# A change to a kernel

A Trainium2 kernel in Tile for eight cores. Each change is traced through the code before it is run; then its result is given, and at the end why.

## The reference

~~~python
import numpy as np
import jax
import jax.numpy as jnp
def _softmax(x, axis=-1):
    return jax.nn.softmax(x, axis=axis)
def _gelu(x):
    return jax.nn.gelu(x, approximate=True)
def _silu(x):
    return jax.nn.silu(x)
def _sigmoid(x):
    return jax.nn.sigmoid(x)
def _layernorm(x, axis=-1, eps=1e-05):
    m = jnp.mean(x, axis=axis, keepdims=True)
    v = jnp.var(x, axis=axis, keepdims=True)
    return (x - m) / jnp.sqrt(v + eps)
def _scatter_add(tgt, idx, src, axis=0):
    return tgt.at[idx].add(src)
def _segment_sum(src, seg, n):
    return jax.ops.segment_sum(src, seg, n)
kernel_name = 'mk_seq_postln_d1_jaxref_r4_20a0b9'
def setup_float32(seed: int=0):
    np.random.seed(seed)
    _w = jnp.asarray
    def _L0_attn_setup():
        import jax, jax.numpy as jnp
        import numpy as np
        HIDDEN = 512
        KEY = 512
        EPS = 1e-05
        key = jax.random.key(0)
        k1, k2, k3 = jax.random.split(key, 3)
        B, S = (4, 512)
        x = jax.random.normal(k1, (B, S, HIDDEN), dtype=jnp.float32)
        bq = 1.0 / np.sqrt(HIDDEN)
        qkv = jax.random.uniform(k2, (HIDDEN, KEY * 3), minval=-bq, maxval=bq, dtype=jnp.float32)
        bo = 1.0 / np.sqrt(KEY)
        o_proj = jax.random.uniform(k3, (KEY, HIDDEN), minval=-bo, maxval=bo, dtype=jnp.float32)
        gamma = jnp.ones((HIDDEN,), dtype=jnp.float32)
        beta = jnp.zeros((HIDDEN,), dtype=jnp.float32)
        return {'x': x, 'qkv': qkv, 'o_proj': o_proj, 'gamma': gamma, 'beta': beta}
    _L0_attn_in = _L0_attn_setup()
    def _L0_ffn_setup():
        import jax, jax.numpy as jnp
        import numpy as np
        TOP_K = 2
        key = jax.random.key(0)
        ks = jax.random.split(key, 5)
        B, S, D, INTER, E = (4, 512, 512, 512, 8)
        x = jax.random.normal(ks[0], (B, S, D), dtype=jnp.float32)
        w1 = jax.random.normal(ks[1], (INTER, D), dtype=jnp.float32) * (1.0 / np.sqrt(D))
        w3 = jax.random.normal(ks[2], (INTER, INTER), dtype=jnp.float32) * (1.0 / np.sqrt(INTER))
        w2 = jax.random.normal(ks[3], (D, INTER), dtype=jnp.float32) * (1.0 / np.sqrt(INTER))
        wr = jax.random.normal(ks[4], (E, D), dtype=jnp.float32) * (1.0 / np.sqrt(D))
        return {'x': x, 'w1': w1, 'w3': w3, 'w2': w2, 'wr': wr}
    _L0_ffn_in = _L0_ffn_setup()
    _d = {'L0_attn_x': _L0_attn_in['x'], 'L0_attn_qkv': _L0_attn_in['qkv'], 'L0_attn_o_proj': _L0_attn_in['o_proj'], 'L0_attn_gamma': _L0_attn_in['gamma'], 'L0_attn_beta': _L0_attn_in['beta'], 'L0_ffn_w1': _L0_ffn_in['w1'], 'L0_ffn_w3': _L0_ffn_in['w3'], 'L0_ffn_w2': _L0_ffn_in['w2'], 'L0_ffn_wr': _L0_ffn_in['wr']}
    _x0 = _d['L0_attn_x']
    _d['L0_attn_x'] = jax.random.normal(jax.random.fold_in(jax.random.key(0), 1), (4, 2048, 512), dtype=_x0.dtype)
    del _x0
    return _d
def reference_float32(L0_attn_x, L0_attn_qkv, L0_attn_o_proj, L0_attn_gamma, L0_attn_beta, L0_ffn_w1, L0_ffn_w3, L0_ffn_w2, L0_ffn_wr):
    def _L0_attn_ref(x, qkv, o_proj, gamma, beta):
        import jax, jax.numpy as jnp
        import numpy as np
        HIDDEN = 512
        KEY = 512
        EPS = 1e-05
        residual = x
        mu = jnp.mean(x, axis=-1, keepdims=True)
        var = jnp.mean((x - mu) ** 2, axis=-1, keepdims=True)
        x_norm = (x - mu) / jnp.sqrt(var + EPS) * gamma + beta
        q = x_norm @ qkv[:, :KEY]
        k = x_norm @ qkv[:, KEY:2 * KEY]
        v = x_norm @ qkv[:, 2 * KEY:]
        scale = 1.0 / jnp.sqrt(jnp.float32(KEY))
        scores = jnp.einsum('bsk,btk->bst', q, k) * scale
        S_len = x.shape[1]
        causal = jnp.tril(jnp.ones((S_len, S_len), dtype=bool))
        scores = jnp.where(causal[None], scores, -jnp.inf)
        attn = jax.nn.softmax(scores, axis=-1)
        out = attn @ v
        out = out @ o_proj
        return out + residual
    def _L0_ffn_ref(x, w1, w3, w2, wr):
        import jax, jax.numpy as jnp
        import numpy as np
        TOP_K = 2
        B, S, D = x.shape
        xr = x.reshape(-1, D)
        route_probs = jax.nn.softmax(xr @ wr.T, axis=-1)
        routes_k, indices_k = jax.lax.top_k(route_probs, TOP_K)
        gates = routes_k / jnp.sum(routes_k, axis=-1, keepdims=True)
        h = jax.nn.silu(xr @ w1.T)
        h = jax.nn.silu(h @ w3.T)
        h = h @ w2.T
        out = jnp.zeros_like(xr)
        for k in range(TOP_K):
            out = out.at[indices_k[:, k]].add(gates[:, k:k + 1] * h)
        return out.reshape(B, S, D)
    x = L0_attn_x
    x = _layernorm(x + _L0_attn_ref(x, L0_attn_qkv, L0_attn_o_proj, L0_attn_gamma, L0_attn_beta), axis=-1)
    x = _layernorm(x + _L0_ffn_ref(x, L0_ffn_w1, L0_ffn_w3, L0_ffn_w2, L0_ffn_wr), axis=-1)
    return x
_drawn_inputs = setup_float32
def setup_float32(seed=0):
    import zlib
    import numpy as np
    out = dict(_drawn_inputs(seed))
    spreads = {'L0_attn_gamma': (1.0, 0.6), 'L0_attn_beta': (0.0, 0.504)}
    factors = {'L0_attn_qkv': 3.067, 'L0_attn_o_proj': 2.912, 'L0_ffn_w1': 8.0, 'L0_ffn_wr': 8.0}
    for name, (base, spread) in spreads.items():
        noise = np.random.default_rng([zlib.crc32(name.encode()), seed]).standard_normal(out[name].shape)
        drawn = base * np.exp(spread * noise) if base else spread * noise
        out[name] = jnp.asarray(drawn.astype(out[name].dtype))
    for name, factor in factors.items():
        out[name] = (out[name] * factor).astype(out[name].dtype)
    return out
def setup_inputs():
    return {k: jnp.asarray(v).astype(jnp.bfloat16) for k, v in setup_float32(0).items()}
def reference(**inputs):
    out = reference_float32(**{k: v.astype(jnp.float32) for k, v in inputs.items()})
    return jax.tree.map(lambda v: v.astype(jnp.bfloat16), out)
~~~

## The kernel

This version passes the check below.

~~~python
import math
from contextlib import ExitStack
import numpy as np
import concourse.bass as bass
from concourse import masks, mybir
from concourse.libnrt import get_dma_mask_from_physical, logical_to_physical_core_id
F32 = mybir.dt.float32
BF16 = mybir.dt.bfloat16
ACT = mybir.ActivationFunctionType
ALU = mybir.AluOpType
AX = mybir.AxisListType
ENG = mybir.EngineType
P = 128
NS = 8
EPS = 1e-5
NEG = -1e30
CHIP = [list(range(8))]
def input_shard_spec():
    blk = ("hbm", ("core_a", "core_b"))
    return {
        "L0_attn_x": (("core_a", "core_b"), None, None),
        "L0_attn_o_proj": (None, "hbm"),
        "L0_ffn_w1": blk,
        "L0_ffn_w3": blk,
        "L0_ffn_w2": blk,
    }
def _mask_table():
    t = np.zeros((2, P, 4 * P), np.float32)
    s = np.arange(P)
    t[:, :, 2 * P:3 * P] = np.where(s[None, :] <= s[:, None], 0.0, NEG)
    t[0, :, 3 * P:] = NEG
    return t
def kernel(tc, ins, outs):
    nc = tc.nc
    out = outs[0]
    x = ins["L0_attn_x"]
    qkv, wo = ins["L0_attn_qkv"], ins["L0_attn_o_proj"]
    gam, bet = ins["L0_attn_gamma"], ins["L0_attn_beta"]
    w1, w3, w2, wr = (ins["L0_ffn_" + n] for n in ("w1", "w3", "w2", "wr"))
    isq = 1.0 / math.sqrt(512.0)
    table = nc.inline_tensor(_mask_table(), name="mask_table")
    with ExitStack() as st:
        const = st.enter_context(tc.sbuf_pool(name="const", bufs=1))
        wk = st.enter_context(tc.sbuf_pool(name="wk", bufs=2))
        sm = st.enter_context(tc.sbuf_pool(name="sm", bufs=8))
        wo_ = st.enter_context(tc.sbuf_pool(name="wo_", bufs=4))
        dr = st.enter_context(tc.tile_pool(name="dr", bufs=1, space=bass.MemoryType.DRAM))
        ps_s = st.enter_context(tc.psum_pool(name="ps_s", bufs=4))
        ps_t = st.enter_context(tc.psum_pool(name="ps_t", bufs=2))
        ps_m = st.enter_context(tc.psum_pool(name="ps_m", bufs=2))
        ident = const.tile([P, P], BF16, name="ident")
        masks.make_identity(nc, ident[:])
        pid_sp = nc.sync.partition_id()
        par_sp = pid_sp % 2
        pid_pool = nc.gpsimd.partition_id()
        nhalf = const.tile([P, 4], F32, name="nhalf")
        nc.gpsimd.memset(nhalf[:], -0.5)
        wqb = const.tile([P, 512], BF16, name="wqb")
        nc.sync.dma_start(wqb[:], qkv.rearrange("(k p) n -> k p n", p=P)[bass.ds(pid_sp // 2, 1), :, 0:512]
                            .rearrange("o p n -> p (o n)"))
        wkb = const.tile([P, 2, 512], BF16, name="wkb")
        nc.sync.dma_start(wkb[:], qkv.rearrange("(h b p) n -> h p b n", h=2, p=P)[bass.ds(par_sp, 1), :, :, 512:1024]
                          .rearrange("o p b n -> p (o b) n"))
        xs = const.tile([P, 16, 512], BF16, name="xs")
        xr = x[0].rearrange("(j two q) f -> two q j f", two=2, q=P)
        xd = xs[:].rearrange("p (j two) f -> p two j f", two=2)
        def xload(w, j0, n):
            sel = par_sp if w == 0 else 1 - par_sp
            nc.sync.dma_start(xd[:, w, j0:j0 + n, :],
                              xr[bass.ds(sel, 1), :, j0:j0 + n, :].rearrange("o q j f -> q (o j) f"))
        xload(0, 0, 1)
        xload(1, 0, 1)
        xload(0, 1, 1)
        xload(1, 1, 1)
        xload(0, 2, 1)
        xload(1, 2, 1)
        wvn = const.tile([P, 512], BF16, name="wvn")
        nc.gpsimd.dma_start(wvn[:], qkv.rearrange("(b p) n -> b p n", p=P)[bass.ds(pid_pool // 2, 1), :, 1024:1536]
                            .rearrange("o p n -> p (o n)"))
        g4 = const.tile([P, 4], BF16, name="g4")
        b4 = const.tile([P, 4], BF16, name="b4")
        nc.gpsimd.dma_start(g4[:], gam.rearrange("(b p) -> p b", p=P))
        nc.gpsimd.dma_start(b4[:], bet.rearrange("(b p) -> p b", p=P))
        mask = const.tile([P, 4 * P], BF16, name="mask")
        nc.gpsimd.dma_start(mask[:], table[bass.ds(pid_pool % 2, 1)].rearrange("o p f -> p (o f)"))
        won = const.tile([P, 4, 256], BF16, name="won")
        nc.sync.dma_start(won[:], wo.rearrange("(b p) n -> p b n", p=P))
        wn = const.tile([P, 3, 2, P], BF16, name="wn")
        for k, w in enumerate((w1, w3, w2)):
            nc.sync.dma_start(wn[:, k], w.rearrange("(b p) n -> p b n", p=P))
        wrs = const.tile([8, 512], BF16, name="wrs")
        iota8 = const.tile([P, 8], F32, name="iota8")
        nc.gpsimd.iota(iota8[:], [[1, 8]], base=0, channel_multiplier=0,
                       allow_small_or_imprecise_dtypes=True)
        frecv = const.tile([P, 8, 32], F32, name="frecv")
        gf = const.tile([P, 4], F32, name="gf")
        wqT = const.tile([P, 4, P], BF16, name="wqT")
        wkT = [const.tile([P, 2, 256], BF16, name="wkT%d" % i) for i in range(2)]
        msh = const.tile([P, 256], BF16, name="msh")
        mall = const.tile([P, 8, 256], BF16, name="mall")
        mm = const.tile([P, 4, 512], BF16, name="mm")
        csb = const.tile([P, 4], F32, name="csb")
        zs = const.tile([P, 16, 512], BF16, name="zs")
        zT = const.tile([P, 4, 2048], BF16, name="zT")
        yT = const.tile([P, 4, 1024], BF16, name="yT")
        wsh = const.tile([P, 4, 256], BF16, name="wsh")
        wall = const.tile([P, 8, 4, 256], BF16, name="wall")
        wvT = const.tile([P, 4, P], BF16, name="wvT")
        bbc = const.tile([P, 4, P], BF16, name="bbc")
        bo = const.tile([P, 512], F32, name="bo")
        xb = const.tile([P, NS, 512], F32, name="xb")
        x1 = const.tile([P, NS, 512], BF16, name="x1")
        x1T = const.tile([P, 4, NS * P], BF16, name="x1T")
        ot = const.tile([P, NS, 512], BF16, name="ot")
        wrT = const.tile([P, 4, 8], BF16, name="wrT")
        gate = const.tile([P, NS, 8], BF16, name="gate")
        lgs = const.tile([P, NS, 8], F32, name="lgs")
        h1 = const.tile([P, 4, NS * P], BF16, name="h1")
        recv = dr.tile([NS, 7, P, 512], BF16, name="recv")
        def wfull(k, b):
            return wall[:, 2 * b:2 * b + 2, k, :]
        def wcols(k, b, c):
            return wall[:, 2 * b + c // 2, k, (c % 2) * P:(c % 2 + 1) * P]
        def m_block(between):
            pt = ps_t.tile([P, 4, P], BF16, name="pt")
            for v in range(4):
                nc.tensor.transpose(pt[:, v, :], wqb[:, v * P:(v + 1) * P], ident[:])
            nc.vector.tensor_copy(wqT[:], pt[:])
            for h in range(2):
                pt = ps_s.tile([P, 2, 2, P], BF16, name="s")
                for v in range(2):
                    for b in range(2):
                        nc.tensor.transpose(pt[:, v, b, :], wkb[:, b, (2 * h + v) * P:(2 * h + v + 1) * P], ident[:])
                if h == 0:
                    nc.scalar.copy(wkT[h][:], pt[:].rearrange("p v b q -> p v (b q)"))
                else:
                    between()
                    nc.vector.tensor_copy(wkT[h][:], pt[:].rearrange("p v b q -> p v (b q)"))
            pm = ps_m.tile([P, 256], F32, name="pm")
            for v in range(4):
                nc.tensor.matmul(pm[:], lhsT=wqT[:, v, :], rhs=wkT[v // 2][:, v % 2, :], start=v == 0, stop=v == 3)
            nc.scalar.mul(msh[:], pm[:], isq)
        def fold_c():
            pc = ps_s.tile([P, 4], F32, name="s")
            for j in range(4):
                for i in range(4):
                    nc.tensor.matmul(pc[:, j:j + 1], lhsT=mall[:, 2 * i + j // 2, (j % 2) * P:(j % 2 + 1) * P],
                                     rhs=b4[:, i:i + 1], start=i == 0, stop=i == 3)
            nc.vector.tensor_tensor(csb[:], pc[:], gf[:], ALU.mult)
        def fold_m():
            for i in range(4):
                src = mall[:, 2 * i:2 * i + 2, :].rearrange("p h c -> p (h c)")
                nc.vector.tensor_scalar(mm[:, i, :], src, gf[:, i:i + 1], None, ALU.mult)
        def prep_blocks():
            pt = ps_t.tile([P, 4, P], BF16, name="pt")
            for v in range(4):
                nc.tensor.transpose(pt[:, v, :], wvn[:, v * P:(v + 1) * P], ident[:])
            nc.scalar.copy(wvT[:], pt[:])
            pt = ps_t.tile([P, 3, 2, P], BF16, name="pt")
            for k in range(3):
                for b in range(2):
                    nc.tensor.transpose(pt[:, k, b, :], wn[:, k, b, :], ident[:])
            nc.scalar.copy(wsh[:, 1:4, :], pt[:].rearrange("p k b q -> p k (b q)"))
        def prep_wvo():
            pw = ps_m.tile([P, 256], F32, name="pm")
            for v in range(4):
                nc.tensor.matmul(pw[:], lhsT=wvT[:, v, :], rhs=won[:, v, :], start=v == 0, stop=v == 3)
            nc.scalar.copy(wsh[:, 0, :], pw[:])
        mvs = {}
        def bn(mv, k, t):
            stt = sm.tile([P, 6], F32, name="stt")
            nc.vector.bn_stats(stt[:], xs[:, t, :])
            nc.vector.bn_aggr(mv[:, k, :], stt[:])
        def rsqrt(mv, n):
            rs = sm.tile([P, n], F32, name="rs")
            nc.gpsimd.tensor_scalar(rs[:], mv[:, :, 1], EPS, None, ALU.add)
            nc.gpsimd.tensor_tensor(rs[:], rs[:], nhalf[:, 0:n], ALU.pow)
            return rs
        def ln_stats(g):
            mv = sm.tile([P, 2, 2], F32, name="mv")
            for t in range(2):
                bn(mv, t, 2 * g + t)
            mvs[g] = (mv, rsqrt(mv, 2))
        def ln_z(g, eng=nc.vector):
            mv, rs = mvs[g]
            for t in range(2):
                eng.tensor_scalar(zs[:, 2 * g + t, :], xs[:, 2 * g + t, :], mv[:, t, 0:1], rs[:, t:t + 1],
                                        ALU.subtract, ALU.mult)
        def double(j):
            nc.gpsimd.tensor_scalar(xb[:, j, :], xs[:, 2 * j, :], 2.0, None, ALU.mult)
        def residual(j):
            nc.gpsimd.tensor_tensor(xb[:, j, :], xb[:, j, :], bo[:], ALU.add)
        def z_transpose(j, copy=nc.scalar.copy):
            pt = ps_t.tile([P, 4, 2, P], BF16, name="pt")
            for t in range(2):
                for b in range(4):
                    nc.tensor.transpose(pt[:, b, t, :], zs[:, 2 * j + t, b * P:(b + 1) * P], ident[:])
            copy(zT[:, :, j * 256:(j + 1) * 256], pt[:].rearrange("p b t q -> p b (t q)"))
        def yproj(j0, n):
            for jb in range(4):
                py = ps_s.tile([P, n * P], F32, name="s")
                for i in range(4):
                    rhs = zT[:, i, j0 * 256:(j0 + n) * 256].rearrange("p (j w q) -> p j w q", w=2, q=P)[:, :, 0, :]
                    nc.tensor.matmul(py[:], lhsT=mm[:, i, jb * P:(jb + 1) * P], rhs=rhs, start=i == 0, stop=i == 3)
                nc.scalar.activation(yT[:, jb, j0 * P:(j0 + n) * P], py[:], ACT.Identity,
                                     scale=gf[:, jb:jb + 1], bias=csb[:, jb:jb + 1])
        S = {}
        def scores(j, then=lambda: None):
            nk = (2 * j + 2) * P
            nch = (nk + 511) // 512
            mx = sm.tile([P, 4], F32, name="mx")
            ss = []
            for c in range(nch):
                lo, hi = c * 512, min(nk, c * 512 + 512)
                s = ps_s.tile([P, 512], F32, name="s")
                last = c == nch - 1
                for b in range(4):
                    nc.tensor.matmul(s[:, 0:hi - lo], lhsT=yT[:, b, j * P:(j + 1) * P], rhs=zT[:, b, lo:hi],
                                     start=b == 0, stop=b == 3)
                if last:
                    n = hi - lo
                    nc.vector.tensor_tensor_reduce(s[:, 0:n], s[:, 0:n], mask[:, 512 - n:512], 1.0, -3e38,
                                                   ALU.add, ALU.max, mx[:, c:c + 1])
                else:
                    nc.vector.reduce_max(mx[:, c:c + 1], s[:, 0:hi - lo], axis=AX.X)
                ss.append((s, lo, hi))
                if c == 0:
                    then()
            S[j] = dict(ss=ss, mx=mx, nch=nch)
        def expo(j):
            d = S[j]
            nch = d["nch"]
            nm = sm.tile([P, 1], F32, name="nm")
            nc.vector.tensor_reduce(nm[:], d["mx"][:, 0:nch], axis=AX.X, op=ALU.max, negate=True)
            pr = wk.tile([P, 2048], BF16, name="pr")
            l4 = sm.tile([P, 4], F32, name="l4")
            for c, (s, lo, hi) in enumerate(d["ss"]):
                nc.scalar.activation(pr[:, lo:hi], s[:, 0:hi - lo], ACT.Exp, bias=nm[:], scale=1.0,
                                     accum_out=l4[:, c:c + 1])
            d.update(pr=pr, l4=l4)
        def ptrans(j):
            d = S[j]
            prT = wk.tile([P, 16, P], BF16, name="prT")
            nt = 2 * j + 2
            for t0 in range(0, nt, 8):
                n = min(8, nt - t0)
                pt = ps_t.tile([P, 8, P], BF16, name="pt")
                for t in range(n):
                    nc.tensor.transpose(pt[:, t, :], d["pr"][:, (t0 + t) * P:(t0 + t + 1) * P], ident[:])
                if t0 == 0:
                    nc.vector.tensor_copy(prT[:, t0:t0 + n, :], pt[:, 0:n, :])
                else:
                    nc.scalar.copy(prT[:, t0:t0 + n, :], pt[:, 0:n, :])
            d["prT"] = prT
        def av(j):
            d = S[j]
            nt = 2 * j + 2
            po = ps_m.tile([P, 4, P], F32, name="pm")
            for b in range(4):
                for t in range(nt):
                    nc.tensor.matmul(po[:, b, :], lhsT=zs[:, t, b * P:(b + 1) * P], rhs=d["prT"][:, t, :],
                                     start=t == 0, stop=t == nt - 1)
            ls = sm.tile([P, 1], F32, name="ls")
            nc.vector.reduce_sum(ls[:], d["l4"][:, 0:d["nch"]], axis=AX.X)
            ri = sm.tile([P, 1], F32, name="ri")
            nc.vector.reciprocal(ri[:], ls[:])
            oT = wo_.tile([P, 4, P], BF16, name="oT")
            nc.vector.tensor_tensor(oT[:], po[:], gf[:].unsqueeze(2).to_broadcast([P, 4, P]), ALU.mult)
            d.update(oT=oT, ri=ri)
        def wvo(j):
            d = S[j]
            pu = ps_m.tile([P, 512], F32, name="pm")
            for b in range(4):
                nc.tensor.matmul(pu[:], lhsT=d["oT"][:, b, :], rhs=wfull(0, b), start=b == 0, stop=b == 3)
            u = wo_.tile([P, 512], F32, name="u")
            nc.vector.scalar_tensor_tensor(u[:], pu[:], d["ri"][:], xb[:, j, :], ALU.mult, ALU.add)
            stt = sm.tile([P, 6], F32, name="stt")
            mv = sm.tile([P, 2], F32, name="mv2")
            nc.vector.bn_stats(stt[:], u[:])
            nc.vector.bn_aggr(mv[:], stt[:])
            rr = sm.tile([P, 2], F32, name="rr")
            nc.gpsimd.tensor_scalar(rr[:, 0:1], mv[:, 1:2], EPS, None, ALU.add)
            nc.gpsimd.tensor_scalar(rr[:, 1:2], mv[:, 1:2], 1.0 + EPS, EPS * EPS, ALU.mult, ALU.add)
            nc.gpsimd.tensor_tensor(rr[:], rr[:], nhalf[:, 0:2], ALU.pow)
            d.update(u=u, mv=mv, rr=rr)
        def norm_x(j):
            d = S[j]
            mv, rr, u = d["mv"], d["rr"], d["u"]
            nc.vector.tensor_scalar(x1[:, j, :], u[:], mv[:, 0:1], rr[:, 0:1], ALU.subtract, ALU.mult)
            nb = sm.tile([P, 1], F32, name="nb")
            nc.gpsimd.tensor_scalar(nb[:], mv[:, 0:1], rr[:, 1:2], -1.0, ALU.mult, ALU.mult)
            d["nb"] = nb
        def norm_o(j):
            d = S[j]
            nc.scalar.activation(ot[:, j, :], d["u"][:], ACT.Identity, scale=d["rr"][:, 1:2], bias=d["nb"][:])
        def x1_transpose(j):
            pt = ps_t.tile([P, 4, P], BF16, name="pt")
            for b in range(4):
                nc.tensor.transpose(pt[:, b, :], x1[:, j, b * P:(b + 1) * P], ident[:])
            nc.vector.tensor_copy(x1T[:, :, j * P:(j + 1) * P], pt[:])
        def logits(g):
            pl = ps_m.tile([P, 4, 8], F32, name="pm")
            for t in range(4):
                j = 4 * g + t
                for b in range(4):
                    nc.tensor.matmul(pl[:, t, :], lhsT=x1T[:, b, j * P:(j + 1) * P], rhs=wrT[:, b, :],
                                     start=b == 0, stop=b == 3)
            nc.vector.tensor_copy(lgs[:, 4 * g:4 * g + 4, :], pl[:])
        def gates(g):
            js = slice(4 * g, 4 * g + 4)
            m8 = sm.tile([P, 4, 8], F32, name="m8")
            i8 = sm.tile([P, 4, 8], mybir.dt.uint32, name="i8")
            for t in range(4):
                nc.vector.max(m8[:, t, :], lgs[:, 4 * g + t, :])
                nc.vector.max_index(i8[:, t, :], m8[:, t, :], lgs[:, 4 * g + t, :])
            idf = sm.tile([P, 4, 2], F32, name="idf")
            nc.vector.tensor_copy(idf[:], i8[:, :, 0:2])
            df = sm.tile([P, 4], F32, name="df")
            nc.vector.tensor_tensor(df[:], m8[:, :, 0], m8[:, :, 1], ALU.subtract)
            th = sm.tile([P, 4], F32, name="th")
            nc.scalar.activation(th[:], df[:], ACT.Tanh, scale=0.5)
            gg = sm.tile([P, 4, 2], F32, name="gg")
            nc.vector.tensor_scalar(gg[:, :, 0], th[:], 0.5, 0.5, ALU.mult, ALU.add)
            nc.vector.tensor_scalar(gg[:, :, 1], th[:], -0.5, 0.5, ALU.mult, ALU.add)
            oh = sm.tile([P, 2, 4, 8], F32, name="oh")
            for k in range(2):
                nc.vector.tensor_tensor(oh[:, k], iota8[:].unsqueeze(1).to_broadcast([P, 4, 8]),
                                        idf[:, :, k:k + 1].to_broadcast([P, 4, 8]), ALU.is_equal)
                nc.vector.tensor_tensor(oh[:, k], oh[:, k], gg[:, :, k:k + 1].to_broadcast([P, 4, 8]), ALU.mult)
            nc.vector.tensor_tensor(gate[:, js, :], oh[:, 0], oh[:, 1], ALU.add)
        def ffn1(j0, n, ibs=range(4)):
            w = slice(j0 * P, (j0 + n) * P)
            for ib in ibs:
                ph = ps_s.tile([P, n * P], F32, name="s")
                for b in range(4):
                    nc.tensor.matmul(ph[:], lhsT=wcols(1, b, ib), rhs=x1T[:, b, w], start=b == 0, stop=b == 3)
                nc.scalar.activation(h1[:, ib, w], ph[:], ACT.Silu)
        def ffn2(j):
            ph = ps_s.tile([P, 512], F32, name="s")
            for b in range(4):
                nc.tensor.matmul(ph[:], lhsT=h1[:, b, j * P:(j + 1) * P], rhs=wfull(2, b),
                                 start=b == 0, stop=b == 3)
            h2 = wk.tile([P, 512], BF16, name="h2")
            nc.scalar.activation(h2[:], ph[:], ACT.Silu)
            S[j]["h2"] = h2
        facc = []
        def facc_add(j):
            if not facc:
                facc.append(ps_m.tile([P, 4, 8], F32, name="pm"))
            for b in range(4):
                nc.tensor.matmul(facc[0][:, b, :], lhsT=S[j]["h2"][:, b * P:(b + 1) * P], rhs=gate[:, j, :],
                                 start=j == 0 and b == 0, stop=j == NS - 1 and b == 3, skip_group_check=True)
        outr = out.rearrange("b (j two q) f -> b two j q f", two=2, q=P)
        def send(cc, arm, dst_ap, src_ap, sem):
            dst = logical_to_physical_core_id(arm.logical - arm.logical % 8)
            cc.remote_dma(dst_ap, src_ap, remote_sem=sem, pid=dst % 8, routing_id=arm.pa.rid,
                          dma_engine_mask=get_dma_mask_from_physical(arm.pa.phys, dst))
        def arrivals(arm):
            return sum(get_dma_mask_from_physical(logical_to_physical_core_id(arm.logical + r),
                                                  arm.pa.phys).bit_count() for r in range(1, 8))
        def gather(cc, j):
            for arm in tc.SwitchCoreId([ENG.Pool], n=128):
                me = arm.logical % 8
                if me:
                    if j < NS:
                        send(cc, arm, recv[j, me - 1], ot[:, j, :], cc.sems[j])
                    else:
                        send(cc, arm, frecv[:, me, :], frecv[:, 0, :], cc.sems[NS])
                    continue
                if j == 0:
                    cc.wait_entry_barrier(synchronizes=[recv[:], frecv[:]])
                    nc.gpsimd.dma_start(outr[0, 0, 0, 8:P], ot[8:P, 0, :])
                elif j < NS:
                    nc.gpsimd.dma_start(outr[0, 0, j], ot[:, j, :])
                if j > 0:
                    cc.wait_inc(cc.sems[j - 1], arrivals(arm), acquire=[recv[j - 1]])
                    nc.gpsimd.dma_start(outr[0, 1, j - 1], recv[j - 1, 0])
                    nc.gpsimd.dma_start(outr[1:4, :, j - 1], recv[j - 1, 1:7].rearrange("(b t) q f -> b t q f", t=2))
                if j == NS:
                    cc.wait_inc(cc.sems[NS], arrivals(arm), acquire=[frecv[:]])
        ordered = {ENG.PE, ENG.Activation, ENG.DVE, ENG.Pool}
        with tc.manual_schedule(engines=ordered):
            warm = sm.tile([P, 1], F32, name="warm")
            nc.vector.memset(warm[:], 0.0)
            nc.scalar.activation(warm[:], warm[:], ACT.Exp)
            mv01 = sm.tile([P, 4, 2], F32, name="mv01")
            m_block(lambda: bn(mv01, 0, 0))
            with tc.collective(replica_groups=CHIP, shared_outs=[mall[:]], sems=1) as cc:
                inc = cc.remote_dma_broadcast_einops(mall[:], msh[:], remote_sem=cc.sems[0], repeat="R p f -> S p R f")
                cc.wait_inc(cc.sems[0], inc, acquire=[mall[:]])
            nc.gpsimd.memset(xs[0:1, 6:16, 0:1], 0.0)
            xload(0, 3, 1)
            xload(1, 3, 1)
            for j0 in (4, 6):
                xload(0, j0, 2)
                xload(1, j0, 2)
            nc.sync.dma_start(wrs[:], wr[:, :])
            for t in range(1, 4):
                bn(mv01, t, t)
            rs01 = rsqrt(mv01, 4)
            for g in range(2):
                mvs[g] = (mv01[:, 2 * g:2 * g + 2, :], rs01[:, 2 * g:2 * g + 2])
            prep_blocks()
            ln_z(0)
            z_transpose(0)
            ln_z(1)
            nc.vector.tensor_copy(gf[:], g4[:])
            z_transpose(1, nc.vector.tensor_copy)
            prep_wvo()
            with tc.collective(replica_groups=CHIP, shared_outs=[wall[:]], sems=1) as cc:
                inc = cc.remote_dma_broadcast_einops(
                    wall[:].rearrange("p r k c -> p r (k c)"), wsh[:].rearrange("p k c -> p (k c)"),
                    remote_sem=cc.sems[0], repeat="R p f -> S p R f")
                cc.wait_inc(cc.sems[0], inc, acquire=[wall[:]])
            fold_m()
            fold_c()
            ln_stats(2)
            nc.gpsimd.memset(frecv[:], 0.0)
            yproj(0, 2)
            ln_z(2)
            ln_stats(3)
            scores(0)
            expo(0)
            z_transpose(2)
            scores(1)
            ln_z(3)
            expo(1)
            ln_stats(4)
            z_transpose(3)
            ln_z(4)
            ln_stats(5)
            ln_z(5, nc.gpsimd)
            ln_stats(6)
            yproj(2, 2)
            ptrans(0)
            ln_z(6, nc.gpsimd)
            z_transpose(4)
            ptrans(1)
            ln_stats(7)
            av(0)
            double(0)
            double(1)
            z_transpose(5)
            scores(2)
            expo(2)
            av(1)
            ln_z(7)
            yproj(4, 2)
            ptrans(2)
            nc.vector.tensor_copy(bbc[:], b4[:].unsqueeze(2).to_broadcast([P, 4, P]))
            double(2)
            scores(3)
            expo(3)
            z_transpose(6)
            av(2)
            double(3)
            double(4)
            pb = ps_m.tile([P, 512], F32, name="pm")
            for b in range(4):
                nc.tensor.matmul(pb[:], lhsT=bbc[:, b, :], rhs=wfull(0, b), start=b == 0, stop=b == 3)
            nc.vector.tensor_copy(bo[:], pb[:])
            residual(0)
            residual(1)
            z_transpose(7)
            ptrans(3)
            wvo(0)
            yproj(6, 2)
            residual(2)
            double(5)
            norm_x(0)
            scores(4)
            expo(4)
            av(3)
            wvo(1)
            residual(3)
            double(6)
            ptr = ps_m.tile([P, 4, 8], BF16, name="pm")
            for b in range(4):
                nc.tensor.transpose(ptr[:, b, :], wrs[:, b * P:(b + 1) * P], ident[0:8, 0:8])
            nc.vector.tensor_copy(wrT[:], ptr[:])
            ptrans(4)
            norm_x(1)
            with tc.collective(replica_groups=CHIP, shared_outs=[recv[:], frecv[:]], sems=NS + 1) as cc:
                wvo(2)
                norm_o(0)
                gather(cc, 0)
                residual(4)
                double(7)
                scores(5)
                expo(5)
                norm_x(2)
                x1_transpose(0)
                x1_transpose(1)
                av(4)
                norm_o(1)
                gather(cc, 1)
                ptrans(5)
                wvo(3)
                norm_o(2)
                gather(cc, 2)
                wvo(4)
                residual(5)
                scores(6, then=lambda: norm_x(3))
                expo(6)
                norm_x(4)
                x1_transpose(2)
                x1_transpose(3)
                av(5)
                norm_o(3)
                gather(cc, 3)
                ptrans(6)
                logits(0)
                wvo(5)
                residual(6)
                norm_o(4)
                scores(7, then=lambda: norm_x(5))
                expo(7)
                residual(7)
                gather(cc, 4)
                x1_transpose(4)
                x1_transpose(5)
                av(6)
                norm_o(5)
                ptrans(7)
                gates(0)
                wvo(6)
                gather(cc, 5)
                ffn1(0, 4)
                norm_x(6)
                av(7)
                norm_o(6)
                x1_transpose(6)
                ffn2(0)
                gather(cc, 6)
                wvo(7)
                ffn2(1)
                ffn1(4, 3)
                norm_x(7)
                facc_add(0)
                ffn2(2)
                facc_add(1)
                norm_o(7)
                x1_transpose(7)
                ffn2(3)
                logits(1)
                gather(cc, 7)
                ffn1(7, 1)
                facc_add(2)
                gates(1)
                ffn2(4)
                facc_add(3)
                ffn2(5)
                ffn2(6)
                facc_add(4)
                ffn2(7)
                for t in range(5, NS):
                    facc_add(t)
                nc.vector.tensor_copy(frecv[:, 0, :], facc[0][:].rearrange("p b e -> p (b e)"))
                gather(cc, NS)
            fsum = const.tile([P, 32], BF16, name="fsum")
            with nc.allow_low_precision(reason="only the stored sum is rounded, for the matmul"):
                nc.vector.tensor_reduce(fsum[:], frecv[:].rearrange("p r c -> p c r"), axis=AX.X, op=ALU.add)
            pf = ps_s.tile([8, 512], F32, name="s")
            nc.tensor.matmul(pf[:], lhsT=ident[:, 0:8], rhs=x1[:, 0, :], start=True, stop=False)
            pg = ps_m.tile([P, 4, 8], F32, name="pm")
            for c in range(4):
                for b in range(4):
                    nc.tensor.matmul(pg[:, c, :], lhsT=wcols(3, b, c), rhs=fsum[:, b * 8:(b + 1) * 8],
                                     start=b == 0, stop=b == 3)
            gsb = const.tile([P, 4, 8], BF16, name="gsb")
            nc.vector.tensor_copy(gsb[:], pg[:])
            for c in range(4):
                nc.tensor.matmul(pf[:, c * P:(c + 1) * P], lhsT=gsb[:, c, :], rhs=ident[:], start=False, stop=c == 3)
            st8 = const.tile([8, 6], F32, name="st8")
            mv8 = const.tile([8, 2], F32, name="mv8")
            r8 = const.tile([8, 1], F32, name="r8")
            nc.vector.bn_stats(st8[:], pf[:])
            nc.vector.bn_aggr(mv8[:], st8[:])
            nc.gpsimd.tensor_scalar(r8[:], mv8[:, 1:2], EPS, None, ALU.add)
            nc.gpsimd.tensor_tensor(r8[:], r8[:], nhalf[0:8, 0:1], ALU.pow)
            fo = const.tile([8, 512], BF16, name="fo")
            nc.vector.tensor_scalar(fo[:], pf[:], mv8[:, 0:1], r8[:], ALU.subtract, ALU.mult)
            nc.sync.dma_start(out[0, 0:8, :], fo[:])
~~~

## The check

Each version is built for the chip and then run in the instruction-level simulator with its race detector on. The run must end, and the outputs must be finite and agree with the reference within bounds. A version can fail by a data race, a semaphore race, a deadlock, NaN or inf, wrong values, a read of memory that it has not written, or a refusal by the build. The simulator fills memory that was never written with NaN and refuses most reads of bytes that still belong to an earlier tile. Tile gives a tile its slot at its first write; tiles of one tag take their slots in the order in which the code first writes them, while other ready work may be reordered; a deadlock over slots is found when the kernel is built.

## Change 1, to the kernel above

~~~diff
--- before.py
+++ after.py
@@ -74,15 +74,16 @@
         xload(1, 1, 1)
         xload(0, 2, 1)
         xload(1, 2, 1)
+        gl = const.tile([P, 1], BF16, name="gl")
+        bl = const.tile([P, 1], BF16, name="bl")
+        nc.gpsimd.dma_start(gl[:], gam.rearrange("(b p) -> p b", p=P)[:, bass.ds(pid_pool // 2, 1)])
+        nc.gpsimd.dma_start(bl[:], bet.rearrange("(b p) -> p b", p=P)[:, bass.ds(pid_pool // 2, 1)])
         wvn = const.tile([P, 512], BF16, name="wvn")
         nc.gpsimd.dma_start(wvn[:], qkv.rearrange("(b p) n -> b p n", p=P)[bass.ds(pid_pool // 2, 1), :, 1024:1536]
                             .rearrange("o p n -> p (o n)"))
         g4 = const.tile([P, 4], BF16, name="g4")
         b4 = const.tile([P, 4], BF16, name="b4")
-        nc.gpsimd.dma_start(g4[:], gam.rearrange("(b p) -> p b", p=P))
-        nc.gpsimd.dma_start(b4[:], bet.rearrange("(b p) -> p b", p=P))
         mask = const.tile([P, 4 * P], BF16, name="mask")
-        nc.gpsimd.dma_start(mask[:], table[bass.ds(pid_pool % 2, 1)].rearrange("o p f -> p (o f)"))
         won = const.tile([P, 4, 256], BF16, name="won")
         nc.sync.dma_start(won[:], wo.rearrange("(b p) n -> p b n", p=P))
         wn = const.tile([P, 3, 2, P], BF16, name="wn")
@@ -96,9 +97,10 @@
         gf = const.tile([P, 4], F32, name="gf")
         wqT = const.tile([P, 4, P], BF16, name="wqT")
         wkT = [const.tile([P, 2, 256], BF16, name="wkT%d" % i) for i in range(2)]
-        msh = const.tile([P, 256], BF16, name="msh")
-        mall = const.tile([P, 8, 256], BF16, name="mall")
-        mm = const.tile([P, 4, 512], BF16, name="mm")
+        msh = const.tile([P, 260], BF16, name="msh")
+        mall = const.tile([P, 8, 260], BF16, name="mall")
+        gls = const.tile([P, 1], F32, name="gls")
+        dsb = const.tile([P, 4], BF16, name="dsb")
         csb = const.tile([P, 4], F32, name="csb")
         zs = const.tile([P, 16, 512], BF16, name="zs")
         zT = const.tile([P, 4, 2048], BF16, name="zT")
@@ -126,6 +128,11 @@
             for v in range(4):
                 nc.tensor.transpose(pt[:, v, :], wqb[:, v * P:(v + 1) * P], ident[:])
             nc.vector.tensor_copy(wqT[:], pt[:])
+            pd = ps_s.tile([P, 4], F32, name="s")
+            for v in range(4):
+                nc.tensor.matmul(pd[:, v:v + 1], lhsT=wqb[:, v * P:(v + 1) * P], rhs=bl[:], start=True, stop=True)
+            nc.vector.tensor_scalar(gls[:], gl[:], isq, None, ALU.mult)
+            nc.vector.tensor_scalar(dsb[:], pd[:], isq, None, ALU.mult)
             for h in range(2):
                 pt = ps_s.tile([P, 2, 2, P], BF16, name="s")
                 for v in range(2):
@@ -136,26 +143,27 @@
                 else:
                     between()
                     nc.vector.tensor_copy(wkT[h][:], pt[:].rearrange("p v b q -> p v (b q)"))
+            pc = ps_s.tile([P, 2], F32, name="s")
+            for h in range(2):
+                for v in range(4):
+                    nc.tensor.matmul(pc[:, h:h + 1], lhsT=wkT[v // 2][:, v % 2, h * P:(h + 1) * P],
+                                     rhs=dsb[:, v:v + 1], start=v == 0, stop=v == 3)
+            nc.scalar.copy(msh[:, 256:260].bitcast(F32), pc[:])
             pm = ps_m.tile([P, 256], F32, name="pm")
             for v in range(4):
                 nc.tensor.matmul(pm[:], lhsT=wqT[:, v, :], rhs=wkT[v // 2][:, v % 2, :], start=v == 0, stop=v == 3)
-            nc.scalar.mul(msh[:], pm[:], isq)
+            nc.scalar.activation(msh[:, 0:256], pm[:], ACT.Identity, scale=gls[:])
         def fold_c():
-            pc = ps_s.tile([P, 4], F32, name="s")
-            for j in range(4):
-                for i in range(4):
-                    nc.tensor.matmul(pc[:, j:j + 1], lhsT=mall[:, 2 * i + j // 2, (j % 2) * P:(j % 2 + 1) * P],
-                                     rhs=b4[:, i:i + 1], start=i == 0, stop=i == 3)
-            nc.vector.tensor_tensor(csb[:], pc[:], gf[:], ALU.mult)
-        def fold_m():
-            for i in range(4):
-                src = mall[:, 2 * i:2 * i + 2, :].rearrange("p h c -> p (h c)")
-                nc.vector.tensor_scalar(mm[:, i, :], src, gf[:, i:i + 1], None, ALU.mult)
-        def prep_blocks():
+            cs = sm.tile([P, 2, 2], F32, name="cs")
+            nc.vector.tensor_reduce(cs[:], mall[:, :, 256:260].bitcast(F32).rearrange("p (i h) c -> p h c i", h=2),
+                                    axis=AX.X, op=ALU.add)
+            nc.vector.tensor_tensor(csb[:], cs[:].rearrange("p h c -> p (h c)"), gf[:], ALU.mult)
+        def prep_v():
             pt = ps_t.tile([P, 4, P], BF16, name="pt")
             for v in range(4):
                 nc.tensor.transpose(pt[:, v, :], wvn[:, v * P:(v + 1) * P], ident[:])
             nc.scalar.copy(wvT[:], pt[:])
+        def prep_w():
             pt = ps_t.tile([P, 3, 2, P], BF16, name="pt")
             for k in range(3):
                 for b in range(2):
@@ -165,7 +173,7 @@
             pw = ps_m.tile([P, 256], F32, name="pm")
             for v in range(4):
                 nc.tensor.matmul(pw[:], lhsT=wvT[:, v, :], rhs=won[:, v, :], start=v == 0, stop=v == 3)
-            nc.scalar.copy(wsh[:, 0, :], pw[:])
+            nc.vector.tensor_copy(wsh[:, 0, :], pw[:])
         mvs = {}
         def bn(mv, k, t):
             stt = sm.tile([P, 6], F32, name="stt")
@@ -201,7 +209,7 @@
                 py = ps_s.tile([P, n * P], F32, name="s")
                 for i in range(4):
                     rhs = zT[:, i, j0 * 256:(j0 + n) * 256].rearrange("p (j w q) -> p j w q", w=2, q=P)[:, :, 0, :]
-                    nc.tensor.matmul(py[:], lhsT=mm[:, i, jb * P:(jb + 1) * P], rhs=rhs, start=i == 0, stop=i == 3)
+                    nc.tensor.matmul(py[:], lhsT=mall[:, 2 * i + jb // 2, (jb % 2) * P:(jb % 2 + 1) * P], rhs=rhs, start=i == 0, stop=i == 3)
                 nc.scalar.activation(yT[:, jb, j0 * P:(j0 + n) * P], py[:], ACT.Identity,
                                      scale=gf[:, jb:jb + 1], bias=csb[:, jb:jb + 1])
         S = {}
@@ -383,8 +391,10 @@
             warm = sm.tile([P, 1], F32, name="warm")
             nc.vector.memset(warm[:], 0.0)
             nc.scalar.activation(warm[:], warm[:], ACT.Exp)
-            mv01 = sm.tile([P, 4, 2], F32, name="mv01")
-            m_block(lambda: bn(mv01, 0, 0))
+            mv0 = sm.tile([P, 2, 2], F32, name="mv")
+            m_block(lambda: bn(mv0, 0, 0))
+            bn(mv0, 1, 1)
+            mvs[0] = (mv0, rsqrt(mv0, 2))
             with tc.collective(replica_groups=CHIP, shared_outs=[mall[:]], sems=1) as cc:
                 inc = cc.remote_dma_broadcast_einops(mall[:], msh[:], remote_sem=cc.sems[0], repeat="R p f -> S p R f")
                 cc.wait_inc(cc.sems[0], inc, acquire=[mall[:]])
@@ -395,40 +405,42 @@
                 xload(0, j0, 2)
                 xload(1, j0, 2)
             nc.sync.dma_start(wrs[:], wr[:, :])
-            for t in range(1, 4):
-                bn(mv01, t, t)
-            rs01 = rsqrt(mv01, 4)
-            for g in range(2):
-                mvs[g] = (mv01[:, 2 * g:2 * g + 2, :], rs01[:, 2 * g:2 * g + 2])
-            prep_blocks()
+            ln_stats(1)
+            nc.gpsimd.dma_start(g4[:], gam.rearrange("(b p) -> p b", p=P))
+            nc.gpsimd.dma_start(mask[:], table[bass.ds(pid_pool % 2, 1)].rearrange("o p f -> p (o f)"))
+            nc.gpsimd.dma_start(b4[:], bet.rearrange("(b p) -> p b", p=P))
+            prep_v()
             ln_z(0)
             z_transpose(0)
             ln_z(1)
+            mv2 = sm.tile([P, 2, 2], F32, name="mv")
+            bn(mv2, 0, 4)
+            z_transpose(1, nc.vector.tensor_copy)
+            prep_w()
             nc.vector.tensor_copy(gf[:], g4[:])
-            z_transpose(1, nc.vector.tensor_copy)
+            fold_c()
+            bn(mv2, 1, 5)
+            mvs[2] = (mv2, rsqrt(mv2, 2))
+            yproj(0, 2)
             prep_wvo()
             with tc.collective(replica_groups=CHIP, shared_outs=[wall[:]], sems=1) as cc:
                 inc = cc.remote_dma_broadcast_einops(
                     wall[:].rearrange("p r k c -> p r (k c)"), wsh[:].rearrange("p k c -> p (k c)"),
                     remote_sem=cc.sems[0], repeat="R p f -> S p R f")
                 cc.wait_inc(cc.sems[0], inc, acquire=[wall[:]])
-            fold_m()
-            fold_c()
-            ln_stats(2)
-            nc.gpsimd.memset(frecv[:], 0.0)
-            yproj(0, 2)
+            ln_stats(3)
             ln_z(2)
-            ln_stats(3)
             scores(0)
             expo(0)
             z_transpose(2)
+            ln_stats(4)
             scores(1)
+            expo(1)
             ln_z(3)
-            expo(1)
-            ln_stats(4)
+            nc.gpsimd.memset(frecv[:], 0.0)
             z_transpose(3)
+            ln_stats(5)
             ln_z(4)
-            ln_stats(5)
             ln_z(5, nc.gpsimd)
             ln_stats(6)
             yproj(2, 2)
~~~

### Trace

1. Hunks in order.
 - New const tiles `gl`, `bl` [P,1] BF16, loaded on the Pool queue ahead of `wvn`. The loads of `g4`, `b4`, `mask` leave the preamble.
 - `msh` becomes [P,260] and `mall` [P,8,260]. `mm` goes; `gls` F32 and `dsb` BF16 arrive.
 - `m_block` gains `pd` (tag "s"), `gls`, `dsb`, `pc` (tag "s"), a write of `msh[:, 256:260].bitcast(F32)`, and a scaled activation for columns 0:256.
 - `fold_c` becomes a reduce over `mall` columns 256:260; `fold_m` goes; `prep_blocks` splits into `prep_v` and `prep_w`; `prep_wvo` copies on VectorE.
 - `yproj` takes its weights from `mall`.
 - Schedule: `mv0` and `mv2` on tag "mv", the late loads, and the moved `fold_c`, `yproj`, `prep_wvo`, `ln_stats` and `frecv` memset.

2. `gl`, `bl`. The source `gam.rearrange("(b p) -> p b", p=P)[:, bass.ds(pid_pool // 2, 1)]` is a [128,1] column. Core 5 takes block 2, the block its `wqb` holds through `pid_sp // 2`. Both tiles are written under these names before `m_block` reads them, and Tile orders the DMA against the matmul and `gls`. Each tile is padded apart from its neighbour, so the 2-byte rows touch no other tile. Closed.

3. `pd`. For v=0, `lhsT=wqb[:, 0:128]`, `rhs=bl[:]`: K = 128 rows of block i, output = 128 keys in column 0. v=3 fills column 3. Each has `start=True`, and by the Trainium skill's PSUM page a starting matmul clears the written bits of the whole bank but not the data. Does that harm earlier columns? Each column is complete in one matmul and nothing adds to it later, so the four values stand. All of [P,4] is written before `dsb` reads it.

4. `pc`. h=0: v=0..3 accumulate in column 0, `lhsT=wkT[v//2][:, v%2, 0:128]`, rhs `dsb[:, v:v+1]`, both bf16 with 128 keys on partitions. h=1 opens only after column 0's last matmul, so its bit clear hits a finished sum. Result: pc[c,h] = isq · Σ_key Wk[par·256+h·128+c, key] · (Wqᵢᵀ βᵢ)[key], which is block i's share of Mᵀβ. The old `csb` used Mᵀβ without the gamma of block i; here too gamma enters only the 0:256 columns. Scaling agrees.

5. Slots. Tag "s" in `m_block` is first written in the order `pd`, `pt` (h=0), `pt` (h=1), `pc`: four slots, four tiles. The following `py` takes `pd`'s slot after `dsb` has read it. Pools give 4+2+2 = 8 banks, unchanged. No wait cycle: on PE `pd` waits only on DMAs; on VectorE `dsb` waits for `pd`, then `bn(mv0,0,0)`, then `wkT[1]`; `pc` waits for both `wkT` copies.

6. `msh` bytes. Row length is 520 bytes; column 256 starts at byte 512, a multiple of 4, and two F32 fill 8 bytes, so 0:256 and 256:260 cover the row. `mall[:, r, 256:260]` starts at 520r+512, again a multiple of 4; r=7 gives 4152. Does the broadcast still match shapes? [P,260] into [P,8,260] under the same pattern: yes. Both writers are ScalarE instructions that the send reads, so Tile puts the waits there. Both operands are SBUF writes of F32 or BF16, legal for ScalarE.

7. `scale=gls[:]`: `gls` = isq·γ of block i per partition, F32, written on VectorE before the activation. Row p of M is row i·128+p, exactly what `fold_m` multiplied by `gf[:, i:i+1]`. The output is `mall` holding scaled M. ScalarE takes a per-partition scale by the Trainium skill's ScalarE page. Bias is left at its default, as in the `Silu` calls.

8. `yproj`: jb=0, i=0 reads `mall[:, 0, 0:128]`; jb=1 reads 128:256 of the same r; jb=2, i=3 reads r=7, 0:128; jb=3 r=7, 128:256. Never into 256:260. Equals the old `mm[:, i, jb*P:(jb+1)*P]`.

9. `fold_c`: bitcast gives [P,8,2]; "(i h) c -> p h c i" with r=2i+h yields [P,2,2,4], steps 130, 1, 260 F32 words, three free dims. The reduce over i writes `cs` [P,2,2] in F32, so no low-precision output. Flattened index 2h+c is the column block par·2+half, matching `gf[:, jb]`. The read sits after `cc.wait_inc(..., acquire=[mall[:]])`, and `gf` is copied on VectorE just before. Closed by those lines.

10. Late loads. `g4`, `mask`, `b4` are issued on Pool after the `mall` wait. First readers: the `gf` copy, the mask reduce in `scores(0)`, the `bbc` copy, all later in program order and tracked by tile. `mask` casts F32 to BF16 and remains on Pool, where casting is allowed. Do earlier instructions read `gf`? `fold_m` is gone; `fold_c` and the first `yproj` follow the copy. No unwritten read.

11. Statistics slots. Tag "mv": groups 0, 1, 2 (`mv2`), 3..7, eight tiles for eight buffers; "rs" also eight, now all n=2. Thus no tile has to be freed early. `mv0` has row 0 written by `between` and row 1 by `bn(mv0, 1, 1)` before `rsqrt(mv0, 2)`. `mv2` rows read xs 4 and 5, loaded by j=2; the memset on 6:16 does not touch them. xs 6,7 come from `xload(.,3,1)` before `ln_stats(3)`.

12. Could the orders deadlock? Pool: rsqrt 0, `mall` send and wait, memset, rsqrt 1, loads, rsqrt 2, `wall` send and wait. The wall send needs `wsh`: blocks 1:4 from ScalarE `prep_w`, block 0 from VectorE after PE's `prep_wvo`, which follows `yproj(0,2)`. That needs `csb`, from `mall` and `g4`, both earlier on Pool. VectorE's `bn(mv2,1,5)` needs no later Pool work. Tag "pt" with two slots: `prep_v`, z0, z1, `prep_w`; the copies for z0 need `ln_z(0)`, whose rsqrt precedes the first wait. No backward edge appears.

13. `frecv` memset now follows the `wall` wait but still precedes the third collective, whose entry wait names `frecv[:]`. Its later Pool neighbours, rsqrt 5 and `ln_z(5, nc.gpsimd)`, read other tiles.

14. Later reads: `ln_z(3)` after `expo(1)` uses `mvs[3]`; `ln_z(2)` uses `mvs[2]`; each was set earlier. No name `mm`, `mv01` or `prep_blocks` is left in use.

15. Weighing: no fault was found. The riskiest new access is the F32 view of `mall` columns 256:260, closed by the full 260-column broadcast, the 4-byte offsets and `acquire=[mall[:]]`. Rounding of `dsb` to bf16 is of the size of roundings already present. What remains is the builder's acceptance of the bitcast slices. The forecast is a pass.

Verdict before the run: it passes the check (chance of passing: 87 in 100).

### Result

The version produced NaN or inf.

~~~text
concourse.bass_interp.WorkerFailure: Worker process crashed during simulation: 1 (exit code 1), 3 (exit code 1), 6 (exit code 1), 7 (exit code 1)
Worker 1 raised bass_rust.NonfiniteError: msh_162 has 3 nan elements, 0.009014423076923078%
(The other workers' errors are in this exception's `raised`, and on stderr.)
~~~

## Trying a fix

The message names worker 1's `msh_162`: 3 NaN elements, 0.009014423076923078%. 3 / (128 · 260) gives that share, so `msh` was counted as 33280 BF16 elements. Workers 3, 6 and 7 also failed; their texts are left out. The line that sets it off is `nc.scalar.copy(msh[:, 256:260].bitcast(F32), pc[:])`. It puts 256 F32 words into 512 BF16 places. The lower half of a word is mantissa bits; where bits 14 to 7 are all ones and some lower bit is set, it reads as a BF16 NaN, though the F32 value is finite. About one in 256 does so. The broadcast likely makes that BF16 read. A repair has to send values of the tile's own dtype: two BF16 partials, 258 columns. `fold_c` holds the matching F32 view of `mall` and must change too.

~~~diff
--- before.py
+++ after.py
@@ -98,6 +98,6 @@
         wqT = const.tile([P, 4, P], BF16, name="wqT")
         wkT = [const.tile([P, 2, 256], BF16, name="wkT%d" % i) for i in range(2)]
-        msh = const.tile([P, 260], BF16, name="msh")
-        mall = const.tile([P, 8, 260], BF16, name="mall")
+        msh = const.tile([P, 258], BF16, name="msh")
+        mall = const.tile([P, 8, 258], BF16, name="mall")
         gls = const.tile([P, 1], F32, name="gls")
         dsb = const.tile([P, 4], BF16, name="dsb")
@@ -149,5 +149,5 @@
                     nc.tensor.matmul(pc[:, h:h + 1], lhsT=wkT[v // 2][:, v % 2, h * P:(h + 1) * P],
                                      rhs=dsb[:, v:v + 1], start=v == 0, stop=v == 3)
-            nc.scalar.copy(msh[:, 256:260].bitcast(F32), pc[:])
+            nc.scalar.copy(msh[:, 256:258], pc[:])
             pm = ps_m.tile([P, 256], F32, name="pm")
             for v in range(4):
@@ -156,5 +156,5 @@
         def fold_c():
             cs = sm.tile([P, 2, 2], F32, name="cs")
-            nc.vector.tensor_reduce(cs[:], mall[:, :, 256:260].bitcast(F32).rearrange("p (i h) c -> p h c i", h=2),
+            nc.vector.tensor_reduce(cs[:], mall[:, :, 256:258].rearrange("p (i h) c -> p h c i", h=2),
                                     axis=AX.X, op=ALU.add)
             nc.vector.tensor_tensor(csb[:], cs[:].rearrange("p h c -> p (h c)"), gf[:], ALU.mult)
~~~

Each element of `msh` is now a rounded finite number, and columns 0:256 and 256:258 cover the whole row, so no half word can read as NaN. The reduce still writes F32 `cs`. The new risk is rounding four partials to BF16; the bias is a modest part of `yT`, which is itself rounded to BF16, so the bounds should hold. A fault in the moved schedule that the early stop hid remains possible, but less likely than a pass. Chance of passing: 86 in 100.

The patched version passed the check.

The run confirms the cause: with only BF16 values in the row the check passes; `fold_c` is only changed to match. It does not show which instruction read `msh`; naming the broadcast stays a guess. "has to send values of the tile's own dtype" is too strong: each element only has to be finite as read. The patch removes the half words that the check refuses, which no consumer of the kernel misread, and gives up F32 partials for rounded ones. The patched version was not run on a chip.

## Why change 1 failed

The rule is that the finiteness check judges the elements that an instruction or a DMA reads in the dtype of the view through which it reads them, here BF16 because `msh[:]` is passed to the broadcast without a bitcast, and not in the dtype in which the bytes were stored. That the elements were judged as BF16 is read from the message's percentage. Before the change `nc.scalar.mul(msh[:], pm[:], isq)` wrote the whole row natively in BF16.

On a chip only the checker objects: every consumer of `mall` reads the bytes in the dtype in which they were written.

The trace in hindsight. Step 6 went wrong. It tested the bitcast for alignment ("starts at byte 512, a multiple of 4") and for legality on ScalarE, which both hold, but never asked what those bytes are when the BF16 tile is read as declared. Step 15 named the matching view of `mall` as the riskiest access, then closed it by the full broadcast, offsets and `acquire=[mall[:]]`, which say nothing about bit patterns. The declaration `msh = const.tile([P, 260], BF16, name="msh")` beside the F32 store was enough to raise the question.

Step 12 also listed `cc.wait_inc` among the Pool's instructions, ahead of later Pool work; steps 10 and 13 place work after a wait, which holds only as the order of the code. By default it executes nothing; later accesses to the acquired buffer wait. The conclusion that no cycle exists survives, and the patched version keeps that same schedule. Step 13's "now follows" is also wrong: the `frecv` memset stood after the `wall` collective before the change too.

To carry over. When a change stores values of one dtype through a bitcast into a tile declared in another, check what the simulator's finiteness scan sees at each later read in the dtype of that read's view, which is the declared dtype only where the read takes no bitcast: the low half of a finite F32, for one, can be a BF16 NaN, whereas finite values stored natively in BF16 stay finite when read.
